# A change to a kernel

A Trainium2 kernel in raw Bass. Each change is traced through the code before it is run; then its result is given, and at the end why.

## The inputs

The reference program's inputs, by name, type and shape:

~~~text
dense_ctx: float32 [2048, 16]
ids: int32 [2048, 40]
tbl_0: float32 [1250, 32]
tbl_1: float32 [1250, 32]
tbl_2: float32 [125000, 32]
tbl_3: float32 [125000, 32]
tbl_4: float32 [125000, 32]
tbl_5: float32 [1250, 32]
tbl_6: float32 [1000, 32]
tbl_7: float32 [125000, 32]
tbl_8: float32 [12500, 32]
tbl_9: float32 [12500, 32]
tbl_10: float32 [1000, 32]
tbl_11: float32 [1250, 32]
tbl_12: float32 [125000, 32]
tbl_13: float32 [1250, 32]
tbl_14: float32 [12500, 32]
tbl_15: float32 [1250, 32]
tbl_16: float32 [12500, 32]
tbl_17: float32 [12500, 32]
tbl_18: float32 [1000, 32]
tbl_19: float32 [1000, 32]
tbl_20: float32 [1250, 32]
tbl_21: float32 [1000, 32]
tbl_22: float32 [125000, 32]
tbl_23: float32 [12500, 32]
tbl_24: float32 [12500, 32]
tbl_25: float32 [1250, 32]
tbl_26: float32 [1250, 32]
tbl_27: float32 [1000, 32]
tbl_28: float32 [1250, 32]
tbl_29: float32 [12500, 32]
tbl_30: float32 [1000, 32]
tbl_31: float32 [1250, 32]
tbl_32: float32 [12500, 32]
tbl_33: float32 [1000, 32]
tbl_34: float32 [1250, 32]
tbl_35: float32 [12500, 32]
tbl_36: float32 [1000, 32]
tbl_37: float32 [12500, 32]
tbl_38: float32 [1250, 32]
tbl_39: float32 [1250, 32]
W_top1: float32 [796, 512]
b_top1: float32 [512]
W_top2: float32 [512, 256]
b_top2: float32 [256]
W_top3: float32 [256, 1]
L0_rec_bilinear_matrices: float32 [780, 32, 32]
~~~

## The kernel

This version passes the check below.

~~~python
from contextlib import ExitStack
import numpy as np
import concourse.bass as bass
from concourse import mybir
P = 128
BATCH = 2048
FIELDS = 40
EMB = 32
DENSE = 16
HID1 = 512
HID2 = 256
CHUNK = 256
BT = CHUNK // P
CHUNKS = BATCH // CHUNK
PER = P // EMB
BLOCKS = FIELDS // PER
BCOLS = BT * P
GROUPS = [(I, J) for J in range(BLOCKS) for I in range(J + 1)]
NG = len(GROUPS)
FIRST = [J * (J + 1) // 2 for J in range(BLOCKS)]
def members(g):
    I, J = GROUPS[g]
    return range(PER if I < J else PER - 1)
PAIRS = [(PER * I + a, PER * J + s) for g, (I, J) in enumerate(GROUPS) for a in members(g) for s in range(PER)
         if PER * I + a < PER * J + s]
PLACE = {pair: n for n, pair in enumerate(PAIRS)}
WCOLS = (1 + len(PAIRS)) * EMB
PIECE = 30
PIECES = len(PAIRS) // PIECE
RAW = PIECE * EMB
RAW_RING = 4
ZK = 8
ZT = (NG + ZK - 1) // ZK
H1T = HID1 // P
H2T = HID2 // P
E_RING = 5
USES = BLOCKS // E_RING
ROWS_PER_BLOCK = PER * BT
FULL = 16
LEAD = 2
PROD_RING = 3
ALU = mybir.AluOpType
ACT = mybir.ActivationFunctionType
F32 = mybir.dt.float32
F32R = mybir.dt.float32r
I32 = mybir.dt.int32
assert len(PAIRS) == PIECE * PIECES and NG % ZK == ZK - 1 and DENSE == 4 * PER and CHUNKS % 2 == 0
def tile_end(g, a):
    I, J = GROUPS[g]
    return (PLACE[PER * I + a, PER * J + PER - 1] + 2) * EMB
def pieces_of_tile(g, a):
    return (tile_end(g, a) - EMB - 1) // RAW + 1
SPLIT_FIRST, SPLIT_TURNED, SPLIT_SPREAD = 4, 2, 4
SPLIT_AFTER = [0] * NG
for g, pieces in ((0, 2), (1, 2), (3, 2), (4, 2), (6, 1), (7, 1), (8, 1), (11, 1), (12, 1), (17, 1)):
    SPLIT_AFTER[g] = pieces
SPLIT_START = SPLIT_FIRST + SPLIT_TURNED + SPLIT_SPREAD
for g in range(22, NG, 2):
    SPLIT_AFTER[g] = min(1, PIECES - SPLIT_START - sum(SPLIT_AFTER))
SPLIT_BY = [SPLIT_START + sum(SPLIT_AFTER[:g]) for g in range(NG)]
assert all(SPLIT_BY[g] >= pieces_of_tile(g, members(g)[-1]) for g in range(NG))
assert SPLIT_BY[-1] + SPLIT_AFTER[-1] == PIECES
def spread_step(J, half):
    return FIRST[J] + min(1 + half, J)
def turn_step(J):
    return max(FIRST[J] - LEAD, spread_step(J - 1, 1) if J > 1 else 0)
def tails_group(J):
    return max(FIRST[J] - 1, 0)
NEXT_TURN = spread_step(BLOCKS - 1, 1) + 1
NEXT_SPREAD = [NEXT_TURN + 2, NEXT_TURN + 3]
NEXT_TAILS = NEXT_TURN + 1
assert NEXT_SPREAD[1] < NG
Z_TWICE = 3
def z_place(T, par):
    return T + Z_TWICE * par if T < Z_TWICE else T + Z_TWICE
def keep_step(T):
    return min((T + 1) * ZK, NG) + 1
MLP_ITEMS = H1T + H2T + 1
MLP_DEPTH = [ZT] * H1T + [H1T] * H2T + [H2T]
MLP_UNITS = [(n, k) for n in range(MLP_ITEMS) for k in range(MLP_DEPTH[n])]
def points():
    for step in range(NG):
        for J in range(1, BLOCKS):
            if turn_step(J) == step:
                yield "turn", J
            for half in range(2):
                if spread_step(J, half) == step:
                    yield "spread", J, half
        yield "step", step
def dealt(at, units):
    part, given = {}, 0
    for point in points():
        part[point] = units[given:given + at.get(point, 0)]
        given += at.get(point, 0)
    assert given == len(units)
    return part
def filled(at, total, steps):
    at = dict(at)
    for step in steps:
        at["step", step] = min(1, total - sum(at.values()))
    return at
MLP_PART = dealt(filled({("turn", 1): 2, ("spread", 1, 0): 2, ("spread", 1, 1): 2, ("turn", 2): 2,
                         ("spread", 2, 0): 1, ("spread", 2, 1): 1, ("turn", 3): 1, ("spread", 3, 0): 1, ("spread", 3, 1): 1},
                        len(MLP_UNITS), range(3, NG, 2)), MLP_UNITS)
LAST_PART = dealt(filled({("turn", 1): 3, ("spread", 1, 0): 3, ("spread", 1, 1): 2, ("turn", 2): 2, ("spread", 2, 0): 1,
                          ("spread", 2, 1): 1, ("turn", 3): 2, ("spread", 3, 0): 2, ("spread", 3, 1): 2, ("turn", 4): 2},
                         len(MLP_UNITS), range(2, NG, 2)), MLP_UNITS)
OWN_FROM = keep_step(Z_TWICE) + 5
EARLY = [(n, k) for k in range(ZT - 3) for n in range(2)]
EARLY_PART = dealt(filled({}, len(EARLY), range(OWN_FROM, NG, 2)), EARLY)
LATE = [(n, k) for k in range(ZT - 1) for n in range(H1T) if (n, k) not in EARLY]
for part in MLP_PART, LAST_PART:
    assert all(n >= H1T for step in range(keep_step(Z_TWICE), NG) for n, k in part["step", step])
assert not any(LAST_PART["step", step] for step in range(OWN_FROM, NG))
def build_tower(nc, t_ids, tables, t_m, t_w1, t_w2, t_cols, t_dense, t_ident, t_pick, t_spread, t_out):
    with ExitStack() as ctx:
        def sb(name, shape, dt=F32):
            return ctx.enter_context(nc.sbuf_tensor(name, shape, dt))
        def sem(name):
            return ctx.enter_context(nc.semaphore(name))
        W = sb("W", [P, WCOLS], F32R)
        S = sb("S", [P, FIELDS - 1, CHUNK], F32R)
        X = sb("X", [P, BLOCKS, CHUNK])
        E = sb("E", [P, E_RING, BT, PER * EMB])
        HL = sb("HL", [P, 2, 2, CHUNK], F32R)
        prod = sb("prod", [P, PROD_RING, PER, CHUNK])
        z = sb("z", [P, ZT + Z_TWICE, CHUNK])
        stage = sb("stage", [P, ZT * HID1 + H1T * HID2])
        cols = sb("cols", [P, H1T + 2 * H2T])
        dense = sb("dense", [P, CHUNK])
        idx = [sb(f"idx{p}", [P, BT * FIELDS], I32) for p in range(2)]
        ident = sb("ident", [P, P])
        pick = sb("pick", [P, 2 * EMB - PER])
        spread = sb("spread", [P, PER, P], F32R)
        h1 = sb("h1", [P, H1T, CHUNK])
        h2 = sb("h2", [P, H2T, CHUNK])
        y = sb("y", [1, CHUNK])
        b1, b2, w3 = cols[:, 0:H1T], cols[:, H1T:H1T + H2T], cols[:, H1T + H2T:]
        w1 = stage[:, 0:ZT * HID1].rearrange("p (t h) -> p t h", t=ZT)
        w2 = stage[:, ZT * HID1:].rearrange("p (t h) -> p t h", t=H1T)
        raw = [stage[:, s * RAW:(s + 1) * RAW] for s in range(RAW_RING)]
        assert RAW_RING * RAW <= ZT * HID1 + H1T * HID2
        spread_raw = prod[:, 0, :, 0:P]
        t_ps = ctx.enter_context(nc.psum_tensor("t_ps", [P, 2, PER, CHUNK], F32))
        turn_ps = ctx.enter_context(nc.psum_tensor("turn_ps", [P, 2 * CHUNK], F32))
        z_ps = ctx.enter_context(nc.psum_tensor("z_ps", [P, 2, 2 * CHUNK], F32))
        mlp_ps = ctx.enter_context(nc.psum_tensor("mlp_ps", [P, 2 * CHUNK], F32))
        consts_in = sem("consts_in")
        mlp_in = sem("mlp_in")
        raw_in = [sem(f"raw_in{s}") for s in range(RAW_RING)]
        idx_in = [sem(f"idx_in{p}") for p in range(2)]
        dense_in = sem("dense_in")
        gathered = [sem(f"gathered{s}") for s in range(E_RING)]
        slot_taken = sem("slot_taken")
        y_out = sem("y_out")
        y_free = sem("y_free")
        spread_ready = sem("spread_ready")
        heads_split = sem("heads_split")
        weights_split = sem("weights_split")
        turned = sem("turned")
        spread_done = sem("spread_done")
        turn_free = sem("turn_free")
        tails = sem("tails")
        t_ready = sem("t_ready")
        mul_done = sem("mul_done")
        summed = sem("summed")
        z_kept = sem("z_kept")
        z_last = sem("z_last")
        mlp_ready = sem("mlp_ready")
        mlp_kept = sem("mlp_kept")
        block = ctx.enter_context(nc.Block())
        @block.sync
        def _(sp):
            def load_ids(c, par):
                sp.dma_start(idx[par][:, :], t_ids[c]).then_inc(idx_in[par], FULL)
            def load_piece(n):
                s = n % RAW_RING
                if n >= RAW_RING:
                    sp.wait_ge(weights_split, n - RAW_RING + 1)
                sp.dma_start(raw[s], t_m[:, n * RAW:(n + 1) * RAW]).then_inc(raw_in[s], FULL)
            def load_dense(c):
                sp.dma_start(dense[:, :], t_dense[c]).then_inc(dense_in, FULL)
            def store_y(c):
                sp.wait_ge(mlp_kept, (c + 1) * MLP_ITEMS)
                sp.dma_start(t_out[c], y[:, :]).then_inc(y_out, FULL)
                sp.wait_ge(y_out, (c + 1) * FULL)
                sp.sem_inc(y_free, 1)
            load_ids(0, 0)
            sp.dma_start(spread_raw, t_spread).then_inc(consts_in, FULL)
            sp.dma_start(ident[:, :], t_ident).then_inc(consts_in, FULL)
            sp.dma_start(pick[:, :], t_pick).then_inc(consts_in, FULL)
            sp.dma_start(cols[:, :], t_cols).then_inc(consts_in, FULL)
            sp.sem_inc(y_free, 1)
            for n in range(RAW_RING):
                load_piece(n)
            load_ids(1, 1)
            load_dense(0)
            for n in range(RAW_RING, PIECES):
                load_piece(n)
            sp.wait_ge(weights_split, PIECES)
            sp.dma_start(w1, t_w1.rearrange("(t p) h -> p t h", p=P)).then_inc(mlp_in, FULL)
            sp.dma_start(w2, t_w2.rearrange("(t p) h -> p t h", p=P)).then_inc(mlp_in, FULL)
            with sp.Fori(0, CHUNKS // 2 - 1) as pair:
                for par in range(2):
                    c = 2 * pair + par
                    sp.wait_ge(turned, (c + 1) * BLOCKS)
                    load_ids(c + 2, par)
                    sp.wait_ge(z_last, c + 1)
                    load_dense(c + 1)
                    store_y(c)
            sp.wait_ge(z_last, CHUNKS - 1)
            load_dense(CHUNKS - 1)
            store_y(CHUNKS - 2)
            store_y(CHUNKS - 1)
            sp.wait_ge(y_out, CHUNKS * FULL)
        @block.gpsimd
        def _(pool):
            def gather_chunk(c, par, first):
                for J in range(BLOCKS):
                    if not first or J >= E_RING:
                        pool.wait_ge(turned, c * BLOCKS + J - E_RING + 1)
                        pool.sem_inc(slot_taken, 1)
                    for bt in range(BT):
                        for s in range(PER):
                            f = J * PER + s
                            pool.indirect_dma_start(
                                out=E[:, J % E_RING, bt, s * EMB:(s + 1) * EMB], out_offset=None,
                                in_=tables[f],
                                in_offset=bass.IndirectOffsetOnAxis(
                                    ap=idx[par][:, bt * FIELDS + f:bt * FIELDS + f + 1], axis=0),
                            ).then_inc(gathered[J % E_RING], FULL)
            for par in range(2):
                pool.wait_ge(idx_in[par], FULL)
                gather_chunk(par, par, par == 0)
            with pool.Fori(1, CHUNKS // 2) as pair:
                for par in range(2):
                    pool.wait_ge(idx_in[par], (pair + 1) * FULL)
                    pool.sem_inc(slot_taken, 1)
                    gather_chunk(2 * pair + par, par, False)
        @block.tensor
        def _(pe):
            def turn(c, J, first):
                pe.wait_ge(gathered[J % E_RING], (c * USES + J // E_RING + 1) * ROWS_PER_BLOCK * FULL)
                if not first:
                    pe.wait_ge(turn_free, c * 3 * BLOCKS + 3 * J)
                for bt in range(BT):
                    last = pe.transpose(turn_ps[:, bt * P:(bt + 1) * P], E[:, J % E_RING, bt, :], ident[:, :])
                last.then_inc(turned, 1)
            def spread_half(c, J, half):
                if half == 0:
                    pe.wait_ge(tails, c * BLOCKS + J + 1)
                pe.wait_ge(turn_free, c * 3 * BLOCKS + 3 * J + 1 + half)
                for n in range(2):
                    last = pe.matmul(turn_ps[:, n * CHUNK:(n + 1) * CHUNK], spread[:, 2 * half + n, :],
                                     HL[:, J % 2, half, :], start=True, stop=True)
                last.then_inc(spread_done, 1)
            def transform(c, g, first):
                I, J = GROUPS[g]
                if g >= 2:
                    pe.wait_ge(mul_done, c * NG + g - 1)
                if I == J:
                    pe.wait_ge(turn_free, c * 3 * BLOCKS + 3 * J + 3)
                if first:
                    pe.wait_ge(weights_split, pieces_of_tile(g, members(g)[-1]))
                for a in members(g):
                    end = tile_end(g, a)
                    last = pe.matmul(t_ps[:, g % 2, a, :], W[:, end - P:end], S[:, PER * I + a, :],
                                     start=True, stop=True)
                last.then_inc(t_ready, 1)
            def sum_pairs(c, g):
                T, k = g // ZK, g % ZK
                pe.wait_ge(mul_done, c * NG + g + 1)
                if k == 0 and T >= 2:
                    pe.wait_ge(z_kept, c * (ZT - 1) + T - 1)
                for a in members(g):
                    peers = [h for h in range(T * ZK, min((T + 1) * ZK, NG)) if a in members(h)]
                    last = pe.matmul(z_ps[a * EMB:(a + 1) * EMB, T % 2, 0:CHUNK],
                                     pick[:, EMB - PER - PER * k:2 * EMB - PER - PER * k],
                                     prod[:, g % PROD_RING, a, :], start=(g == peers[0]), stop=(g == peers[-1]))
                last.then_inc(summed, 1)
            def mlp_matmul(done, par, n, k):
                if n == 0 and k == 0:
                    pe.wait_ge(mlp_in, 2 * FULL)
                    pe.wait_ge(z_kept, done * (ZT - 1))
                if n == 0 and k == ZT - 1:
                    pe.wait_ge(z_last, done)
                if n > 0 and k == 0:
                    pe.wait_ge(mlp_kept, (done - 1) * MLP_ITEMS + n)
                if n < H1T:
                    out, weights, x = mlp_ps[:, 0:CHUNK], w1[:, k, n * P:(n + 1) * P], z[:, z_place(k, par), :]
                elif n < H1T + H2T:
                    m = n - H1T
                    out, weights, x = mlp_ps[:, 0:CHUNK], w2[:, k, m * P:(m + 1) * P], h1[:, k, :]
                else:
                    out, weights, x = mlp_ps[0:1, 0:CHUNK], w3[:, k:k + 1], h2[:, k, :]
                last = pe.matmul(out, weights, x, start=(k == 0), stop=(k == MLP_DEPTH[n] - 1))
                if k == MLP_DEPTH[n] - 1:
                    last.then_inc(mlp_ready, 1)
            def mlp_after(c, par, first, last, *point):
                if not first:
                    for n, k in (LAST_PART if last else MLP_PART)[point]:
                        mlp_matmul(c, 1 - par, n, k)
            def own_matmul(n, k):
                bank = mlp_ps if n < 2 else turn_ps
                if n % 2 == 0:
                    if k < ZT - 1:
                        pe.wait_ge(z_kept, (CHUNKS - 1) * (ZT - 1) + k + 1)
                    else:
                        pe.wait_ge(z_last, CHUNKS)
                last = pe.matmul(bank[:, n % 2 * CHUNK:(n % 2 + 1) * CHUNK], w1[:, k, n * P:(n + 1) * P],
                                 z[:, z_place(k, (CHUNKS - 1) % 2), :], start=(k == 0 and n % 2 == 0),
                                 stop=(k == ZT - 1), skip_group_check=True)
                if k == ZT - 1:
                    last.then_inc(mlp_ready, 1)
            def chunk(c, par, first=False, last=False):
                for step in range(NG + 2):
                    for J in range(1, BLOCKS):
                        if turn_step(J) == step:
                            turn(c, J, False)
                            mlp_after(c, par, first, last, "turn", J)
                        for half in range(2):
                            if spread_step(J, half) == step:
                                spread_half(c, J, half)
                                mlp_after(c, par, first, last, "spread", J, half)
                    if step == NEXT_TURN and not last:
                        turn(c + 1, 0, False)
                    for half in range(2):
                        if step == NEXT_SPREAD[half] and not last:
                            spread_half(c + 1, 0, half)
                    if step < NG:
                        transform(c, step, first)
                    if step >= 2:
                        sum_pairs(c, step - 2)
                    if step < NG:
                        mlp_after(c, par, first, last, "step", step)
                    if last and step == OWN_FROM:
                        pe.wait_ge(mlp_kept, c * MLP_ITEMS)
                    if last and step < NG:
                        for n, k in EARLY_PART["step", step]:
                            own_matmul(n, k)
                if not first and not last:
                    pe.wait_ge(mlp_kept, c * MLP_ITEMS)
            def last_mlp():
                pe.wait_ge(turn_free, CHUNKS * 3 * BLOCKS)
                for n, k in LATE + [(n, ZT - 1) for n in range(H1T)]:
                    own_matmul(n, k)
                for m in range(H2T):
                    for k in range(H1T):
                        if m == 0:
                            pe.wait_ge(mlp_kept, (CHUNKS - 1) * MLP_ITEMS + k + 1)
                        last = pe.matmul(t_ps[:, m, 0, :], w2[:, k, m * P:(m + 1) * P], h1[:, k, :],
                                         start=(k == 0), stop=(k == H1T - 1))
                    last.then_inc(mlp_ready, 1)
                for k in range(H2T):
                    pe.wait_ge(mlp_kept, (CHUNKS - 1) * MLP_ITEMS + H1T + k + 1)
                    last = pe.matmul(t_ps[0:1, 0, PER // 2, :], w3[:, k:k + 1], h2[:, k, :],
                                     start=(k == 0), stop=(k == H2T - 1))
                last.then_inc(mlp_ready, 1)
            pe.wait_ge(consts_in, 4 * FULL)
            pe.wait_ge(spread_ready, 1)
            turn(0, 0, True)
            for half in range(2):
                spread_half(0, 0, half)
            chunk(0, 0, first=True)
            with pe.Fori(0, CHUNKS // 2 - 1) as pair:
                chunk(2 * pair + 1, 1)
                chunk(2 * pair + 2, 0)
            chunk(CHUNKS - 1, 1, last=True)
            last_mlp()
        @block.scalar
        def _(act):
            def split_heads(n):
                s = n % RAW_RING
                act.wait_ge(raw_in[s], (n // RAW_RING + 1) * FULL)
                nc.scalar.activation(W[:, EMB + n * RAW:EMB + (n + 1) * RAW], raw[s], ACT.Copy).then_inc(heads_split, 1)
            def keep_turned(c, J):
                src = turn_ps[:, 0:CHUNK]
                act.wait_ge(turned, c * BLOCKS + J + 1)
                nc.scalar.activation(X[:, J, :], src, ACT.Copy)
                nc.scalar.activation(HL[0:P // 2, J % 2, 0, :], src[0:P // 2, :], ACT.Copy)
                nc.scalar.activation(HL[P // 2:P, J % 2, 1, :], src[P // 2:P, :], ACT.Copy).then_inc(turn_free, 1)
            def keep_spread(c, J, half):
                f = J * PER + 2 * half
                kept = min(f + 2, FIELDS - 1) - f
                act.wait_ge(spread_done, c * 2 * BLOCKS + 2 * J + half + 1)
                nc.scalar.activation(S[:, f:f + kept, :], turn_ps[:, 0:kept * CHUNK].rearrange(
                    "p (f b) -> p f b", f=kept), ACT.Copy).then_inc(turn_free, 1)
            def keep_z(c, par, T):
                act.wait_ge(summed, c * NG + (T + 1) * ZK)
                nc.scalar.activation(z[:, z_place(T, par), :], z_ps[:, T % 2, 0:CHUNK], ACT.Copy).then_inc(z_kept, 1)
            def keep_mlp(done, n):
                act.wait_ge(mlp_ready, (done - 1) * MLP_ITEMS + n + 1)
                if n < H1T:
                    out = nc.scalar.activation(h1[:, n, :], mlp_ps[:, 0:CHUNK], ACT.Relu, bias=b1[:, n:n + 1])
                elif n < H1T + H2T:
                    m = n - H1T
                    out = nc.scalar.activation(h2[:, m, :], mlp_ps[:, 0:CHUNK], ACT.Relu, bias=b2[:, m:m + 1])
                else:
                    act.wait_ge(y_free, done)
                    out = nc.scalar.activation(y[:, :], mlp_ps[0:1, 0:CHUNK], ACT.Copy)
                out.then_inc(mlp_kept, 1)
            def keep_mlp_after(c, first, last, *point):
                if not first:
                    for n, k in (LAST_PART if last else MLP_PART)[point]:
                        if k == MLP_DEPTH[n] - 1:
                            keep_mlp(c, n)
            def keep_last_mlp():
                base = (CHUNKS - 1) * MLP_ITEMS
                for n in range(H1T):
                    act.wait_ge(mlp_ready, base + n // 2 * 2 + 2)
                    src = (mlp_ps if n < 2 else turn_ps)[:, n % 2 * CHUNK:(n % 2 + 1) * CHUNK]
                    nc.scalar.activation(h1[:, n, :], src, ACT.Relu, bias=b1[:, n:n + 1]).then_inc(mlp_kept, 1)
                for m in range(H2T):
                    act.wait_ge(mlp_ready, base + H1T + m + 1)
                    nc.scalar.activation(h2[:, m, :], t_ps[:, m, 0, :], ACT.Relu, bias=b2[:, m:m + 1]).then_inc(mlp_kept, 1)
                act.wait_ge(mlp_ready, base + MLP_ITEMS)
                act.wait_ge(y_free, CHUNKS)
                nc.scalar.activation(y[:, :], t_ps[0:1, 0, PER // 2, :], ACT.Copy).then_inc(mlp_kept, 1)
            def chunk(c, par, first=False, last=False):
                for step in range(NG + 2):
                    for J in range(1, BLOCKS):
                        if turn_step(J) == step:
                            keep_turned(c, J)
                            keep_mlp_after(c, first, last, "turn", J)
                        for half in range(2):
                            if spread_step(J, half) == step:
                                keep_spread(c, J, half)
                                keep_mlp_after(c, first, last, "spread", J, half)
                    if step == NEXT_TURN and not last:
                        keep_turned(c + 1, 0)
                    for half in range(2):
                        if step == NEXT_SPREAD[half] and not last:
                            keep_spread(c + 1, 0, half)
                    for T in range(ZT - 1):
                        if keep_step(T) == step:
                            keep_z(c, par, T)
                    if step < NG:
                        keep_mlp_after(c, first, last, "step", step)
                        if first:
                            for n in range(SPLIT_BY[step], SPLIT_BY[step] + SPLIT_AFTER[step]):
                                split_heads(n)
            act.wait_ge(consts_in, 4 * FULL)
            nc.scalar.activation(spread[:, :, :], spread_raw, ACT.Copy).then_inc(spread_ready, 1)
            for n in range(SPLIT_FIRST):
                split_heads(n)
            keep_turned(0, 0)
            for n in range(SPLIT_FIRST, SPLIT_FIRST + SPLIT_TURNED):
                split_heads(n)
            for half in range(2):
                keep_spread(0, 0, half)
            for n in range(SPLIT_FIRST + SPLIT_TURNED, SPLIT_START):
                split_heads(n)
            chunk(0, 0, first=True)
            with act.Fori(0, CHUNKS // 2 - 1) as pair:
                chunk(2 * pair + 1, 1)
                chunk(2 * pair + 2, 0)
            chunk(CHUNKS - 1, 1, last=True)
            keep_last_mlp()
        @block.vector
        def _(dve):
            def split_tails(n):
                part = slice(EMB + n * RAW, EMB + (n + 1) * RAW)
                dve.wait_ge(heads_split, n + 1)
                nc.vector.tensor_tensor(W[P // 2:P, part], raw[n % RAW_RING][P // 2:P, :], W[P // 2:P, part].bitcast(F32),
                                        ALU.subtract).then_inc(weights_split, 1)
            def take_tails(c, J):
                dve.wait_ge(turn_free, c * 3 * BLOCKS + 3 * J + 1)
                low, high = slice(0, P // 2), slice(P // 2, P)
                nc.vector.tensor_tensor(HL[high, J % 2, 0, :], X[low, J, :], HL[low, J % 2, 0, :].bitcast(F32),
                                        ALU.subtract)
                nc.vector.tensor_tensor(HL[low, J % 2, 1, :], X[high, J, :], HL[high, J % 2, 1, :].bitcast(F32),
                                        ALU.subtract).then_inc(tails, 1)
            def multiply(c, g):
                J, n = GROUPS[g][1], len(members(g))
                dve.wait_ge(t_ready, c * NG + g + 1)
                if g >= PROD_RING:
                    dve.wait_ge(summed, c * NG + g - PROD_RING + 1)
                nc.vector.tensor_tensor(prod[:, g % PROD_RING, 0:n, :], t_ps[:, g % 2, 0:n, :],
                                        X[:, J, :].unsqueeze(1).broadcast_to([P, n, CHUNK]),
                                        ALU.mult).then_inc(mul_done, 1)
            def chunk(c, par, first=False, last=False):
                for g in range(NG):
                    for J in range(1, BLOCKS):
                        if tails_group(J) == g:
                            take_tails(c, J)
                    if g == NEXT_TAILS and not last:
                        take_tails(c + 1, 0)
                    multiply(c, g)
                    if first:
                        for n in range(SPLIT_BY[g], SPLIT_BY[g] + SPLIT_AFTER[g]):
                            split_tails(n)
                dve.wait_ge(summed, (c + 1) * NG)
                dve.wait_ge(dense_in, (c + 1) * FULL)
                nc.vector.tensor_tensor(z[:, z_place(ZT - 1, par), :], z_ps[:, (ZT - 1) % 2, 0:CHUNK], dense[:, :],
                                        ALU.add).then_inc(z_last, 1)
            nc.vector.memset(W[:, 0:EMB].bitcast(F32), 0.0)
            for n in range(SPLIT_FIRST):
                split_tails(n)
            take_tails(0, 0)
            for n in range(SPLIT_FIRST, SPLIT_START):
                split_tails(n)
            chunk(0, 0, first=True)
            with dve.Fori(0, CHUNKS // 2 - 1) as pair:
                chunk(2 * pair + 1, 1)
                chunk(2 * pair + 2, 0)
            chunk(CHUNKS - 1, 1, last=True)
def pair_index(i, j):
    return i * FIELDS - i * (i + 1) // 2 + j - i - 1
def laid_out(inputs):
    ids = np.asarray(inputs["ids"]).reshape(CHUNKS, BT, P, FIELDS).transpose(0, 2, 1, 3)
    arrays = {"ids": np.ascontiguousarray(ids.reshape(CHUNKS, P, BT * FIELDS))}
    for f in range(FIELDS):
        arrays[f"tbl_{f}"] = np.ascontiguousarray(inputs[f"tbl_{f}"])
    M = np.asarray(inputs["L0_rec_bilinear_matrices"])
    W1 = np.asarray(inputs["W_top1"])
    pairs = FIELDS * (FIELDS - 1) // 2
    m = np.stack([M[pair_index(i, j)] for i, j in PAIRS], axis=1)
    w1 = np.zeros((ZT * P, HID1), W1.dtype)
    for g, (I, J) in enumerate(GROUPS):
        for a in members(g):
            for s in range(PER):
                if PER * I + a < PER * J + s:
                    w1[g // ZK * P + EMB * a + PER * (g % ZK) + s] = W1[pair_index(PER * I + a, PER * J + s)]
    x = np.asarray(inputs["dense_ctx"])
    dense = np.zeros((CHUNKS, P, CHUNK), x.dtype)
    for r in range(DENSE):
        row = EMB * (r // PER) + PER * (NG % ZK) + r % PER
        w1[(ZT - 1) * P + row] = W1[pairs + r]
        dense[:, row, :] = x[:, r].reshape(CHUNKS, CHUNK)
    arrays["m"] = np.concatenate([m.reshape(EMB, len(PAIRS) * EMB)] * PER)
    arrays["w1"] = w1
    arrays["dense"] = dense
    arrays["w2"] = np.ascontiguousarray(inputs["W_top2"])
    arrays["cols"] = np.concatenate([np.asarray(inputs[key]).reshape(-1, P) for key in ("b_top1", "b_top2", "W_top3")]).T.copy()
    arrays["ident"] = np.eye(P, dtype=np.float32)
    pick = np.zeros((P, 2 * EMB - PER), np.float32)
    spread = np.zeros((P, PER, P), np.float32)
    for r in range(P):
        pick[r, EMB - PER + r // EMB] = 1
        quadrant, row = divmod(r, EMB)
        for s in range(PER):
            if quadrant % 2 == s % 2:
                head = (quadrant < 2) == (s < 2)
                for q in (0, 2) if head else (1, 3):
                    spread[r, s, q * EMB + row] = 1
    arrays["pick"] = pick
    arrays["spread"] = spread
    return arrays
def kernel(**inputs):
    import concourse.bacc as bacc
    from concourse.bass_utils import run_bass_kernel_spmd
    nc = bacc.Bacc("TRN2", target_bir_lowering=False, num_devices=1)
    arrays = laid_out(inputs)
    ap = {name: nc.dram_tensor(f"in_{name}", a.shape, mybir.dt.from_np(a.dtype), kind="ExternalInput").ap()
          for name, a in arrays.items()}
    out = nc.dram_tensor("out_y", (CHUNKS, 1, CHUNK), F32, kind="ExternalOutput").ap()
    build_tower(nc, ap["ids"], [ap[f"tbl_{f}"] for f in range(FIELDS)], ap["m"], ap["w1"], ap["w2"],
                ap["cols"], ap["dense"], ap["ident"], ap["pick"], ap["spread"], out)
    result = run_bass_kernel_spmd(nc, [{f"in_{name}": a for name, a in arrays.items()}], core_ids=[0])
    return np.asarray(result.results[0]["out_y"]).reshape(BATCH, 1)
~~~

## The check

Each version is built for the chip and then run in the instruction-level simulator with its race detector on. The run must end, and the outputs must be finite and agree with the reference within bounds. A version can fail by a data race, a semaphore race, a deadlock, NaN or inf, wrong values, a read of memory that it has not written, or a refusal by the build. The simulator fills memory that was never written with NaN and refuses most reads of bytes that still belong to an earlier tile.

## Change 1, to the kernel above

~~~diff
--- before.py
+++ after.py
@@ -21,6 +21,10 @@
 def members(g):
     I, J = GROUPS[g]
     return range(PER if I < J else PER - 1)
+HOT = 6
+ORDER = [HOT] + [f for f in range(1, HOT)] + [0] + [f for f in range(HOT + 1, FIELDS)]
+HOT_T = 8
+HOT_RING = 2
 PAIRS = [(PER * I + a, PER * J + s) for g, (I, J) in enumerate(GROUPS) for a in members(g) for s in range(PER)
          if PER * I + a < PER * J + s]
 PLACE = {pair: n for n, pair in enumerate(PAIRS)}
@@ -35,16 +39,23 @@
 H2T = HID2 // P
 E_RING = 5
 USES = BLOCKS // E_RING
-ROWS_PER_BLOCK = PER * BT
 FULL = 16
 LEAD = 2
 PROD_RING = 3
+X_RING = 3
+X_SLOT = [J % X_RING for J in range(BLOCKS - 2)] + [0, 2]
 ALU = mybir.AluOpType
 ACT = mybir.ActivationFunctionType
 F32 = mybir.dt.float32
 F32R = mybir.dt.float32r
 I32 = mybir.dt.int32
 assert len(PAIRS) == PIECE * PIECES and NG % ZK == ZK - 1 and DENSE == 4 * PER and CHUNKS % 2 == 0
+def gathered_fields(J):
+    return range(1 if J == 0 else 0, PER)
+def landed(c, J):
+    peers = [K for K in range(BLOCKS) if K % E_RING == J % E_RING]
+    counts = [len(gathered_fields(K)) * BT for K in peers]
+    return c * sum(counts) + sum(counts[:peers.index(J) + 1])
 def tile_end(g, a):
     I, J = GROUPS[g]
     return (PLACE[PER * I + a, PER * J + PER - 1] + 2) * EMB
@@ -69,7 +80,9 @@
 NEXT_TURN = spread_step(BLOCKS - 1, 1) + 1
 NEXT_SPREAD = [NEXT_TURN + 2, NEXT_TURN + 3]
 NEXT_TAILS = NEXT_TURN + 1
-assert NEXT_SPREAD[1] < NG
+HOT_STEP = [FIRST[BLOCKS - 1] + 1 + k for k in range(HOT_T)]
+HOT_KEEP = HOT_STEP[-1] + 1
+assert NEXT_SPREAD[1] < NG and HOT_KEEP < NG
 Z_TWICE = 3
 def z_place(T, par):
     return T + Z_TWICE * par if T < Z_TWICE else T + Z_TWICE
@@ -101,7 +114,7 @@
     return at
 MLP_PART = dealt(filled({("turn", 1): 2, ("spread", 1, 0): 2, ("spread", 1, 1): 2, ("turn", 2): 2,
                          ("spread", 2, 0): 1, ("spread", 2, 1): 1, ("turn", 3): 1, ("spread", 3, 0): 1, ("spread", 3, 1): 1},
-                        len(MLP_UNITS), range(3, NG, 2)), MLP_UNITS)
+                        len(MLP_UNITS), [*range(3, keep_step(Z_TWICE), 2), *range(keep_step(Z_TWICE), HOT_STEP[0])]), MLP_UNITS)
 LAST_PART = dealt(filled({("turn", 1): 3, ("spread", 1, 0): 3, ("spread", 1, 1): 2, ("turn", 2): 2, ("spread", 2, 0): 1,
                           ("spread", 2, 1): 1, ("turn", 3): 2, ("spread", 3, 0): 2, ("spread", 3, 1): 2, ("turn", 4): 2},
                          len(MLP_UNITS), range(2, NG, 2)), MLP_UNITS)
@@ -109,10 +122,12 @@
 EARLY = [(n, k) for k in range(ZT - 3) for n in range(2)]
 EARLY_PART = dealt(filled({}, len(EARLY), range(OWN_FROM, NG, 2)), EARLY)
 LATE = [(n, k) for k in range(ZT - 1) for n in range(H1T) if (n, k) not in EARLY]
+assert not any(MLP_PART["step", step] for step in range(HOT_STEP[0], NG))
 for part in MLP_PART, LAST_PART:
     assert all(n >= H1T for step in range(keep_step(Z_TWICE), NG) for n, k in part["step", step])
 assert not any(LAST_PART["step", step] for step in range(OWN_FROM, NG))
-def build_tower(nc, t_ids, tables, t_m, t_w1, t_w2, t_cols, t_dense, t_ident, t_pick, t_spread, t_out):
+def build_tower(nc, t_ids, tables, t_m, t_w1, t_w2, t_cols, t_dense, t_ident, t_pick, t_spread, t_hot_table,
+                t_hot_ids, t_hot_rows, t_out):
     with ExitStack() as ctx:
         def sb(name, shape, dt=F32):
             return ctx.enter_context(nc.sbuf_tensor(name, shape, dt))
@@ -120,7 +135,7 @@
             return ctx.enter_context(nc.semaphore(name))
         W = sb("W", [P, WCOLS], F32R)
         S = sb("S", [P, FIELDS - 1, CHUNK], F32R)
-        X = sb("X", [P, BLOCKS, CHUNK])
+        X = sb("X", [P, X_RING, CHUNK])
         E = sb("E", [P, E_RING, BT, PER * EMB])
         HL = sb("HL", [P, 2, 2, CHUNK], F32R)
         prod = sb("prod", [P, PROD_RING, PER, CHUNK])
@@ -135,12 +150,17 @@
         h1 = sb("h1", [P, H1T, CHUNK])
         h2 = sb("h2", [P, H2T, CHUNK])
         y = sb("y", [1, CHUNK])
+        hot_table = sb("hot_table", [P, HOT_T, P], F32R)
+        hot_ids = sb("hot_ids", [P, CHUNK], I32)
+        hot_rows = sb("hot_rows", [P, HOT_T + 1])
+        hot = sb("hot", [P, HOT_RING, CHUNK], F32R)
         b1, b2, w3 = cols[:, 0:H1T], cols[:, H1T:H1T + H2T], cols[:, H1T + H2T:]
         w1 = stage[:, 0:ZT * HID1].rearrange("p (t h) -> p t h", t=ZT)
         w2 = stage[:, ZT * HID1:].rearrange("p (t h) -> p t h", t=H1T)
         raw = [stage[:, s * RAW:(s + 1) * RAW] for s in range(RAW_RING)]
         assert RAW_RING * RAW <= ZT * HID1 + H1T * HID2
         spread_raw = prod[:, 0, :, 0:P]
+        hot_raw = prod[:, 1, 0, :].rearrange("p (t e) -> p t e", t=HOT_T)
         t_ps = ctx.enter_context(nc.psum_tensor("t_ps", [P, 2, PER, CHUNK], F32))
         turn_ps = ctx.enter_context(nc.psum_tensor("turn_ps", [P, 2 * CHUNK], F32))
         z_ps = ctx.enter_context(nc.psum_tensor("z_ps", [P, 2, 2 * CHUNK], F32))
@@ -149,12 +169,20 @@
         mlp_in = sem("mlp_in")
         raw_in = [sem(f"raw_in{s}") for s in range(RAW_RING)]
         idx_in = [sem(f"idx_in{p}") for p in range(2)]
+        hot_ids_in = sem("hot_ids_in")
         dense_in = sem("dense_in")
         gathered = [sem(f"gathered{s}") for s in range(E_RING)]
+        blanked = sem("blanked")
         slot_taken = sem("slot_taken")
         y_out = sem("y_out")
         y_free = sem("y_free")
         spread_ready = sem("spread_ready")
+        hot_heads = sem("hot_heads")
+        hot_split = sem("hot_split")
+        hot_squared = sem("hot_squared")
+        hot_ready = sem("hot_ready")
+        hot_used = sem("hot_used")
+        hot_kept = sem("hot_kept")
         heads_split = sem("heads_split")
         weights_split = sem("weights_split")
         turned = sem("turned")
@@ -180,12 +208,17 @@
                 sp.dma_start(raw[s], t_m[:, n * RAW:(n + 1) * RAW]).then_inc(raw_in[s], FULL)
             def load_dense(c):
                 sp.dma_start(dense[:, :], t_dense[c]).then_inc(dense_in, FULL)
+            def load_hot_ids(c):
+                sp.dma_start(hot_ids[:, :], t_hot_ids[c]).then_inc(hot_ids_in, FULL)
             def store_y(c):
                 sp.wait_ge(mlp_kept, (c + 1) * MLP_ITEMS)
                 sp.dma_start(t_out[c], y[:, :]).then_inc(y_out, FULL)
                 sp.wait_ge(y_out, (c + 1) * FULL)
                 sp.sem_inc(y_free, 1)
             load_ids(0, 0)
+            load_hot_ids(0)
+            sp.dma_start(hot_rows[:, :], t_hot_rows).then_inc(consts_in, FULL)
+            sp.dma_start(hot_raw, t_hot_table).then_inc(consts_in, FULL)
             sp.dma_start(spread_raw, t_spread).then_inc(consts_in, FULL)
             sp.dma_start(ident[:, :], t_ident).then_inc(consts_in, FULL)
             sp.dma_start(pick[:, :], t_pick).then_inc(consts_in, FULL)
@@ -197,6 +230,8 @@
             load_dense(0)
             for n in range(RAW_RING, PIECES):
                 load_piece(n)
+            sp.wait_ge(hot_ready, HOT_T)
+            load_hot_ids(1)
             sp.wait_ge(weights_split, PIECES)
             sp.dma_start(w1, t_w1.rearrange("(t p) h -> p t h", p=P)).then_inc(mlp_in, FULL)
             sp.dma_start(w2, t_w2.rearrange("(t p) h -> p t h", p=P)).then_inc(mlp_in, FULL)
@@ -205,6 +240,8 @@
                     c = 2 * pair + par
                     sp.wait_ge(turned, (c + 1) * BLOCKS)
                     load_ids(c + 2, par)
+                    sp.wait_ge(hot_ready, (c + 2) * HOT_T)
+                    load_hot_ids(c + 2)
                     sp.wait_ge(z_last, c + 1)
                     load_dense(c + 1)
                     store_y(c)
@@ -220,8 +257,10 @@
                     if not first or J >= E_RING:
                         pool.wait_ge(turned, c * BLOCKS + J - E_RING + 1)
                         pool.sem_inc(slot_taken, 1)
+                    if J == 0:
+                        pool.memset(E[:, 0, :, 0:EMB], 0.0).then_inc(blanked, 1)
                     for bt in range(BT):
-                        for s in range(PER):
+                        for s in gathered_fields(J):
                             f = J * PER + s
                             pool.indirect_dma_start(
                                 out=E[:, J % E_RING, bt, s * EMB:(s + 1) * EMB], out_offset=None,
@@ -240,7 +279,9 @@
         @block.tensor
         def _(pe):
             def turn(c, J, first):
-                pe.wait_ge(gathered[J % E_RING], (c * USES + J // E_RING + 1) * ROWS_PER_BLOCK * FULL)
+                pe.wait_ge(gathered[J % E_RING], landed(c, J) * FULL)
+                if J == 0:
+                    pe.wait_ge(blanked, c + 1)
                 if not first:
                     pe.wait_ge(turn_free, c * 3 * BLOCKS + 3 * J)
                 for bt in range(BT):
@@ -250,7 +291,7 @@
                 if half == 0:
                     pe.wait_ge(tails, c * BLOCKS + J + 1)
                 pe.wait_ge(turn_free, c * 3 * BLOCKS + 3 * J + 1 + half)
-                for n in range(2):
+                for n in range(1 if J == half == 0 else 0, 2):
                     last = pe.matmul(turn_ps[:, n * CHUNK:(n + 1) * CHUNK], spread[:, 2 * half + n, :],
                                      HL[:, J % 2, half, :], start=True, stop=True)
                 last.then_inc(spread_done, 1)
@@ -258,6 +299,8 @@
                 I, J = GROUPS[g]
                 if g >= 2:
                     pe.wait_ge(mul_done, c * NG + g - 1)
+                if g == 0:
+                    pe.wait_ge(hot_kept, c + 1)
                 if I == J:
                     pe.wait_ge(turn_free, c * 3 * BLOCKS + 3 * J + 3)
                 if first:
@@ -282,6 +325,7 @@
                 if n == 0 and k == 0:
                     pe.wait_ge(mlp_in, 2 * FULL)
                     pe.wait_ge(z_kept, done * (ZT - 1))
+                    pe.wait_ge(hot_kept, done + 1)
                 if n == 0 and k == ZT - 1:
                     pe.wait_ge(z_last, done)
                 if n > 0 and k == 0:
@@ -300,6 +344,10 @@
                 if not first:
                     for n, k in (LAST_PART if last else MLP_PART)[point]:
                         mlp_matmul(c, 1 - par, n, k)
+            def hot_matmul(c, k):
+                pe.wait_ge(hot_ready, c * HOT_T + k + 1)
+                pe.matmul(mlp_ps[:, 0:CHUNK], hot_table[:, k, :], hot[:, k % HOT_RING, :], start=(k == 0),
+                          stop=(k == HOT_T - 1)).then_inc(hot_used, 1)
             def own_matmul(n, k):
                 bank = mlp_ps if n < 2 else turn_ps
                 if n % 2 == 0:
@@ -333,13 +381,15 @@
                         sum_pairs(c, step - 2)
                     if step < NG:
                         mlp_after(c, par, first, last, "step", step)
+                    if step == HOT_STEP[0] and not first and not last:
+                        pe.wait_ge(mlp_kept, c * MLP_ITEMS)
+                    if step in HOT_STEP and not last:
+                        hot_matmul(c + 1, HOT_STEP.index(step))
                     if last and step == OWN_FROM:
                         pe.wait_ge(mlp_kept, c * MLP_ITEMS)
                     if last and step < NG:
                         for n, k in EARLY_PART["step", step]:
                             own_matmul(n, k)
-                if not first and not last:
-                    pe.wait_ge(mlp_kept, c * MLP_ITEMS)
             def last_mlp():
                 pe.wait_ge(turn_free, CHUNKS * 3 * BLOCKS)
                 for n, k in LATE + [(n, ZT - 1) for n in range(H1T)]:
@@ -356,7 +406,10 @@
                     last = pe.matmul(t_ps[0:1, 0, PER // 2, :], w3[:, k:k + 1], h2[:, k, :],
                                      start=(k == 0), stop=(k == H2T - 1))
                 last.then_inc(mlp_ready, 1)
-            pe.wait_ge(consts_in, 4 * FULL)
+            pe.wait_ge(consts_in, 6 * FULL)
+            pe.wait_ge(hot_split, 1)
+            for k in range(HOT_T):
+                hot_matmul(0, k)
             pe.wait_ge(spread_ready, 1)
             turn(0, 0, True)
             for half in range(2):
@@ -376,15 +429,28 @@
             def keep_turned(c, J):
                 src = turn_ps[:, 0:CHUNK]
                 act.wait_ge(turned, c * BLOCKS + J + 1)
-                nc.scalar.activation(X[:, J, :], src, ACT.Copy)
+                nc.scalar.activation(X[:, X_SLOT[J], :], src, ACT.Copy)
                 nc.scalar.activation(HL[0:P // 2, J % 2, 0, :], src[0:P // 2, :], ACT.Copy)
                 nc.scalar.activation(HL[P // 2:P, J % 2, 1, :], src[P // 2:P, :], ACT.Copy).then_inc(turn_free, 1)
             def keep_spread(c, J, half):
-                f = J * PER + 2 * half
-                kept = min(f + 2, FIELDS - 1) - f
+                skipped = 1 if J == half == 0 else 0
+                f, end = J * PER + 2 * half + skipped, min(J * PER + 2 * half + 2, FIELDS - 1)
                 act.wait_ge(spread_done, c * 2 * BLOCKS + 2 * J + half + 1)
-                nc.scalar.activation(S[:, f:f + kept, :], turn_ps[:, 0:kept * CHUNK].rearrange(
-                    "p (f b) -> p f b", f=kept), ACT.Copy).then_inc(turn_free, 1)
+                src = turn_ps[:, skipped * CHUNK:(skipped + end - f) * CHUNK].rearrange("p (f b) -> p f b", f=end - f)
+                nc.scalar.activation(S[:, f:end, :], src, ACT.Copy).then_inc(turn_free, 1)
+            def make_hot(c, k, first):
+                if k == 0:
+                    act.wait_ge(hot_ids_in, (c + 1) * FULL)
+                if not first or k >= HOT_RING:
+                    act.wait_ge(hot_used, c * HOT_T + k - HOT_RING + 1)
+                tile = hot[:, k % HOT_RING, :]
+                nc.scalar.activation(tile, hot_ids[:, :], ACT.Square, bias=hot_rows[:, k:k + 1]).then_inc(hot_squared, 1)
+                act.wait_ge(hot_squared, c * HOT_T + k + 1)
+                nc.scalar.activation(tile, tile.bitcast(F32), ACT.Relu, scale=-1.0,
+                                     bias=hot_rows[:, HOT_T:HOT_T + 1]).then_inc(hot_ready, 1)
+            def keep_hot(c):
+                act.wait_ge(hot_used, (c + 1) * HOT_T)
+                nc.scalar.activation(S[:, 0, :], mlp_ps[:, 0:CHUNK], ACT.Copy).then_inc(hot_kept, 1)
             def keep_z(c, par, T):
                 act.wait_ge(summed, c * NG + (T + 1) * ZK)
                 nc.scalar.activation(z[:, z_place(T, par), :], z_ps[:, T % 2, 0:CHUNK], ACT.Copy).then_inc(z_kept, 1)
@@ -436,11 +502,21 @@
                             keep_z(c, par, T)
                     if step < NG:
                         keep_mlp_after(c, first, last, "step", step)
+                        if step + HOT_RING in HOT_STEP and not last:
+                            make_hot(c + 1, HOT_STEP.index(step + HOT_RING), False)
+                        if step == HOT_KEEP and not last:
+                            keep_hot(c + 1)
                         if first:
                             for n in range(SPLIT_BY[step], SPLIT_BY[step] + SPLIT_AFTER[step]):
                                 split_heads(n)
-            act.wait_ge(consts_in, 4 * FULL)
+            act.wait_ge(consts_in, 6 * FULL)
+            for q in (0, 2):
+                head = nc.scalar.activation(hot_table[:, :, q * EMB:(q + 1) * EMB], hot_raw, ACT.Copy)
+            head.then_inc(hot_heads, 1)
             nc.scalar.activation(spread[:, :, :], spread_raw, ACT.Copy).then_inc(spread_ready, 1)
+            for k in range(HOT_T):
+                make_hot(0, k, True)
+            keep_hot(0)
             for n in range(SPLIT_FIRST):
                 split_heads(n)
             keep_turned(0, 0)
@@ -466,9 +542,9 @@
             def take_tails(c, J):
                 dve.wait_ge(turn_free, c * 3 * BLOCKS + 3 * J + 1)
                 low, high = slice(0, P // 2), slice(P // 2, P)
-                nc.vector.tensor_tensor(HL[high, J % 2, 0, :], X[low, J, :], HL[low, J % 2, 0, :].bitcast(F32),
+                nc.vector.tensor_tensor(HL[high, J % 2, 0, :], X[low, X_SLOT[J], :], HL[low, J % 2, 0, :].bitcast(F32),
                                         ALU.subtract)
-                nc.vector.tensor_tensor(HL[low, J % 2, 1, :], X[high, J, :], HL[high, J % 2, 1, :].bitcast(F32),
+                nc.vector.tensor_tensor(HL[low, J % 2, 1, :], X[high, X_SLOT[J], :], HL[high, J % 2, 1, :].bitcast(F32),
                                         ALU.subtract).then_inc(tails, 1)
             def multiply(c, g):
                 J, n = GROUPS[g][1], len(members(g))
@@ -476,7 +552,7 @@
                 if g >= PROD_RING:
                     dve.wait_ge(summed, c * NG + g - PROD_RING + 1)
                 nc.vector.tensor_tensor(prod[:, g % PROD_RING, 0:n, :], t_ps[:, g % 2, 0:n, :],
-                                        X[:, J, :].unsqueeze(1).broadcast_to([P, n, CHUNK]),
+                                        X[:, X_SLOT[J], :].unsqueeze(1).broadcast_to([P, n, CHUNK]),
                                         ALU.mult).then_inc(mul_done, 1)
             def chunk(c, par, first=False, last=False):
                 for g in range(NG):
@@ -494,6 +570,11 @@
                 nc.vector.tensor_tensor(z[:, z_place(ZT - 1, par), :], z_ps[:, (ZT - 1) % 2, 0:CHUNK], dense[:, :],
                                         ALU.add).then_inc(z_last, 1)
             nc.vector.memset(W[:, 0:EMB].bitcast(F32), 0.0)
+            dve.wait_ge(hot_heads, 1)
+            for q in (0, 2):
+                tail = nc.vector.tensor_tensor(hot_table[:, :, (q + 1) * EMB:(q + 2) * EMB], hot_raw,
+                                               hot_table[:, :, q * EMB:(q + 1) * EMB].bitcast(F32), ALU.subtract)
+            tail.then_inc(hot_split, 1)
             for n in range(SPLIT_FIRST):
                 split_tails(n)
             take_tails(0, 0)
@@ -507,20 +588,22 @@
 def pair_index(i, j):
     return i * FIELDS - i * (i + 1) // 2 + j - i - 1
 def laid_out(inputs):
-    ids = np.asarray(inputs["ids"]).reshape(CHUNKS, BT, P, FIELDS).transpose(0, 2, 1, 3)
+    ids = np.asarray(inputs["ids"])[:, ORDER].reshape(CHUNKS, BT, P, FIELDS).transpose(0, 2, 1, 3)
     arrays = {"ids": np.ascontiguousarray(ids.reshape(CHUNKS, P, BT * FIELDS))}
-    for f in range(FIELDS):
+    for f in ORDER[1:]:
         arrays[f"tbl_{f}"] = np.ascontiguousarray(inputs[f"tbl_{f}"])
     M = np.asarray(inputs["L0_rec_bilinear_matrices"])
     W1 = np.asarray(inputs["W_top1"])
     pairs = FIELDS * (FIELDS - 1) // 2
-    m = np.stack([M[pair_index(i, j)] for i, j in PAIRS], axis=1)
+    m = np.stack([M[pair_index(ORDER[i], ORDER[j])] if ORDER[i] < ORDER[j] else M[pair_index(ORDER[j], ORDER[i])].T
+                  for i, j in PAIRS], axis=1)
     w1 = np.zeros((ZT * P, HID1), W1.dtype)
     for g, (I, J) in enumerate(GROUPS):
         for a in members(g):
             for s in range(PER):
                 if PER * I + a < PER * J + s:
-                    w1[g // ZK * P + EMB * a + PER * (g % ZK) + s] = W1[pair_index(PER * I + a, PER * J + s)]
+                    w1[g // ZK * P + EMB * a + PER * (g % ZK) + s] = W1[
+                        pair_index(*sorted((ORDER[PER * I + a], ORDER[PER * J + s])))]
     x = np.asarray(inputs["dense_ctx"])
     dense = np.zeros((CHUNKS, P, CHUNK), x.dtype)
     for r in range(DENSE):
@@ -532,6 +615,15 @@
     arrays["dense"] = dense
     arrays["w2"] = np.ascontiguousarray(inputs["W_top2"])
     arrays["cols"] = np.concatenate([np.asarray(inputs[key]).reshape(-1, P) for key in ("b_top1", "b_top2", "W_top3")]).T.copy()
+    table = np.asarray(inputs[f"tbl_{HOT}"])
+    padded = np.zeros((HOT_T * P, EMB), table.dtype)
+    padded[:len(table)] = table
+    arrays["hot_table"] = np.ascontiguousarray(padded.reshape(HOT_T, P, EMB).transpose(1, 0, 2))
+    hot_ids = np.asarray(inputs["ids"])[:, HOT].reshape(CHUNKS, 1, CHUNK)
+    arrays["hot_ids"] = np.ascontiguousarray(np.broadcast_to(hot_ids, (CHUNKS, P, CHUNK)))
+    hot_rows = np.ones((P, HOT_T + 1), np.float32)
+    hot_rows[:, :HOT_T] = -np.arange(HOT_T * P).reshape(HOT_T, P).T
+    arrays["hot_rows"] = hot_rows
     arrays["ident"] = np.eye(P, dtype=np.float32)
     pick = np.zeros((P, 2 * EMB - PER), np.float32)
     spread = np.zeros((P, PER, P), np.float32)
@@ -554,7 +646,8 @@
     ap = {name: nc.dram_tensor(f"in_{name}", a.shape, mybir.dt.from_np(a.dtype), kind="ExternalInput").ap()
           for name, a in arrays.items()}
     out = nc.dram_tensor("out_y", (CHUNKS, 1, CHUNK), F32, kind="ExternalOutput").ap()
-    build_tower(nc, ap["ids"], [ap[f"tbl_{f}"] for f in range(FIELDS)], ap["m"], ap["w1"], ap["w2"],
-                ap["cols"], ap["dense"], ap["ident"], ap["pick"], ap["spread"], out)
+    build_tower(nc, ap["ids"], [None] + [ap[f"tbl_{f}"] for f in ORDER[1:]], ap["m"], ap["w1"], ap["w2"],
+                ap["cols"], ap["dense"], ap["ident"], ap["pick"], ap["spread"],
+                ap["hot_table"], ap["hot_ids"], ap["hot_rows"], out)
     result = run_bass_kernel_spmd(nc, [{f"in_{name}": a for name, a in arrays.items()}], core_ids=[0])
     return np.asarray(result.results[0]["out_y"]).reshape(BATCH, 1)
~~~

### Trace

**Step 1. The diff in order.**
- Constants: `HOT = 6`, `ORDER`, `HOT_T = 8`, `HOT_RING = 2`. `X_RING = 3`, `X_SLOT = [0,1,2,0,1,2,0,1,0,2]`.
- `gathered_fields` and `landed` replace `ROWS_PER_BLOCK`. `HOT_STEP` is 46..53, `HOT_KEEP` 54.
- `MLP_PART` is filled densely from step 33 to 42.
- SBUF: `X` shrinks; `hot_table`, `hot_ids`, `hot_rows`, `hot` are new; `hot_raw` lies in `prod` slot 1.
- New semaphores: `hot_ids_in`, `blanked`, `hot_heads`, `hot_split`, `hot_squared`, `hot_ready`, `hot_used`, `hot_kept`.
- Sync: six constant DMAs, `load_hot_ids`.
- Pool: memset of `E[:, 0, :, 0:EMB]`, one gather fewer per `bt` in block 0.
- PE: `landed`, `blanked`, a shortened first spread, `hot_kept` waits, `hot_matmul` into `mlp_ps`; the end-of-chunk `mlp_kept` wait moves to step 46.
- ACT: `X_SLOT`, a skipped column, `make_hot`, `keep_hot`. DVE: `X_SLOT`, tails of the hot table.
- Host: permutation, transposed matrices, hot arrays.

**Step 2. SBUF space.** Bytes per partition: W 99,968; S 39,936; X 3,072; E 5,120; HL 4,096; prod 12,288; z 10,240; stage 18,432; cols 32; dense 1,024; idx 640; ident 512; pick 240; spread 2,048; h1 4,096; h2 2,048; y 1,024. That makes 204,816. The new tensors add 4,096 + 1,024 + 36 + 2,048, giving 212,020. The Trainium skill's SBUF page leaves about 208 KiB, 212,992 bytes. The old total was 211,984, so growth is 36 bytes plus padding, and it fits. PSUM stays at 4+1+2+1 = 8 banks.

**Step 3. Can a three-slot X be overwritten early?** Turn steps for J=1..9 are 0, 2, 5, 8, 13, 19, 26, 34, 43. J=3 takes slot 0 after group 0; at step 5 PE has passed `transform(4)`, which waited for three multiplies. J=8 takes slot 0 from J=6, last group 27; by step 34 PE has waited for 32 multiplies. J=9 takes slot 2 from J=5, last group 20. The tight case is the next chunk's J=0 at step 48, taking slot 0 from J=8, last group 44. `transform(47)` waited for `mul_done` at 46, so groups through 45 are finished, and ACT follows PE through `turned`. J=1 and J=2 of the next chunk take slots 1 and 2 from J=7 and J=9; `sum_pairs(c, 54)` closes those. `take_tails` precedes the multiplies on DVE.

**Step 4. Gather counts and the blanked column.** Slot 0 holds J=0 and J=5, with 6 and 8 gathers. `landed(0,0)=6`, `landed(0,5)=14`, `landed(1,0)=20`; other slots give 8 and 16. The memset for chunk c>0 follows `turned >= 10c-4`, which is block 5 of the previous chunk. Block 5's gathers rewrite these columns only after `turned` passes block 0, and PE waited on `blanked, c + 1` before that transpose. The gathers beside the memset hit other columns. The zero X rows matter only for s=0 of block 0, never a valid second field, so `w1` holds zeros there and nothing is NaN.

**Step 5. Spread of block 0.** With J=half=0 only n=1 runs, into columns 256..511. `skipped=1`, `f=1`, `end=2`; the source is exactly 256:512. J=9 half 1 gives f=38, end=39. No unwritten PSUM is read. `S[:, 0, :]` comes only from `keep_hot`, and its first reader waits on `hot_kept, c + 1`.

**Step 6. Startup.** `consts_in` receives 6 increments of 16, and PE and ACT wait for all. ACT writes heads to columns 0:32 and 64:96; DVE, after `hot_heads`, writes 32:64 and 96:128, so every column is written. Its two SBUF inputs both start at partition 0. `make_hot(0,2)` waits for `hot_used >= 1`; PE supplies it after `hot_split`, which needs only `hot_heads`. No cycle. `prod` slot 1 is overwritten by `multiply(0,1)`, after all reads of `hot_raw`.

**Step 7. The one-hot values.** `Square` of id minus row gives 0 or at least 1; `Relu(1 - x)` gives 1 or 0. The read-after-write on ACT is closed by `act.wait_ge(hot_squared, c * HOT_T + k + 1)`. Integer input and a `[P,1]` fp32 bias suit ACT. The matmul yields head, tail, head, tail by quadrant, matching `spread`'s layout for S. All four matmul operands involved are written as F32R.

**Step 8. Hot ring and ids.** `make_hot(c,0)` waits for `hot_used >= 8c-1`, meaning k=6 of the previous chunk left slot 0; k=1 needs 8c. `load_hot_ids(c+2)` follows `hot_ready >= 8(c+2)`, after all reads of chunk c+1's ids. Does `load_hot_ids(1)` arrive? It follows all `load_piece` calls. PIECES is 26, SPLIT_START 10, listed splits 14, then steps 22 and 24; all are split by step 24, while ACT asks at step 44.

**Step 9. Step-wise deadlock.** ACT's `make_hot` for k runs at step 44+k and waits for matmul k-2, at PE step 44+k, once k is at least 2. PE's matmul k at step 46+k needs ACT step 44+k. At step 48 PE turns block 0 after ACT's step 47 spread; at step 50 it needs tails from DVE group 49, which needs ACT step 48. `keep_hot` at 54 needs PE step 53. Nothing points backward.

**Step 10. `mlp_ps` sharing and the new deal.** Units total 28+8+2 = 38. Thirteen sit at turn/spread points and fifteen at steps 3..31, exactly the 28 first-layer units; ten fill steps 33..42. ACT's z overwrite at step 33 waits for PE sums issued after those reads. Step 46 waits for `mlp_kept` at 7c before hot matmul 0. In chunk 0 the bank was released by the g=0 `hot_kept` wait. After `keep_hot(c+1)`, the next writer waits for `hot_kept >= done + 1`, with done=c+1, the right count. The last chunk needs 8 and gets 8. The removed end wait is covered by this chain.

**Step 11. S[0] reuse.** The last reader in a chunk is group 45, issued before the step 53 matmul. The PE page says matmuls complete in program order, so `hot_used` covers it.

**Step 12. Host.** Positions 0 and 6 swap. When ORDER[i] > ORDER[j] the matrix is transposed, which preserves the bilinear value; `sorted` picks the same W1 row. Row k*128+p agrees between `hot_rows` and the transposed table. Table 6 has 1,000 rows; the padding line requires at most 1,024.

**Step 13. Weighing.** No fault was followed to an end. The riskiest new access is the block 0 overwrite of X slot 0 at step 48, closed by `pe.wait_ge(mul_done, c * NG + g - 1)`. Remaining doubt lies in the thin SBUF margin. The forecast is a pass.

Verdict before the run: it passes the check (chance of passing: 86 in 100).

### Result

The version passed the check.

## Why change 1 passed

A near version failed with a data race:

~~~text
RaceCondition: Single-core race (core 0)
READ(hot) without proper synchronization with prior op WRITE(hot) which is Activation instruction #4, but this READ is only synchronized with Activation instructions through #0.
Prior Instruction I-4782 : ACT Activation wait:S[hot_ids_in]>=16 out=[dt.float32r@hot_set:[[512, 128], [1, 256]]] in=[dt.int32@hot_ids_set:[[256, 128], [1, 256]], dt.float32@hot_rows_set:[[9, 128], [1, 1]], 1, 0] func=ActivationFunctionType.Square 
[cut]
~~~

From that version to this one:

~~~diff
--- before.py
+++ after.py
@@ -180,4 +180,5 @@
         hot_heads = sem("hot_heads")
         hot_split = sem("hot_split")
+        hot_squared = sem("hot_squared")
         hot_ready = sem("hot_ready")
         hot_used = sem("hot_used")
@@ -438,13 +439,12 @@
                 src = turn_ps[:, skipped * CHUNK:(skipped + end - f) * CHUNK].rearrange("p (f b) -> p f b", f=end - f)
                 nc.scalar.activation(S[:, f:end, :], src, ACT.Copy).then_inc(turn_free, 1)
-            def make_hot(c, k):
+            def make_hot(c, k, first):
                 if k == 0:
                     act.wait_ge(hot_ids_in, (c + 1) * FULL)
-                if isinstance(c, int) and c == 0 and k < HOT_RING:
-                    pass
-                else:
+                if not first or k >= HOT_RING:
                     act.wait_ge(hot_used, c * HOT_T + k - HOT_RING + 1)
                 tile = hot[:, k % HOT_RING, :]
-                nc.scalar.activation(tile, hot_ids[:, :], ACT.Square, bias=hot_rows[:, k:k + 1])
+                nc.scalar.activation(tile, hot_ids[:, :], ACT.Square, bias=hot_rows[:, k:k + 1]).then_inc(hot_squared, 1)
+                act.wait_ge(hot_squared, c * HOT_T + k + 1)
                 nc.scalar.activation(tile, tile.bitcast(F32), ACT.Relu, scale=-1.0,
                                      bias=hot_rows[:, HOT_T:HOT_T + 1]).then_inc(hot_ready, 1)
@@ -504,5 +504,5 @@
                         keep_mlp_after(c, first, last, "step", step)
                         if step + HOT_RING in HOT_STEP and not last:
-                            make_hot(c + 1, HOT_STEP.index(step + HOT_RING))
+                            make_hot(c + 1, HOT_STEP.index(step + HOT_RING), False)
                         if step == HOT_KEEP and not last:
                             keep_hot(c + 1)
@@ -516,5 +516,5 @@
             nc.scalar.activation(spread[:, :, :], spread_raw, ACT.Copy).then_inc(spread_ready, 1)
             for k in range(HOT_T):
-                make_hot(0, k)
+                make_hot(0, k, True)
             keep_hot(0)
             for n in range(SPLIT_FIRST):
~~~

`make_hot` is where ordering is easiest to lose. `Square` writes `tile`, and the following `Relu` reads and rewrites the same bytes, both on the Activation engine. The passing version puts `.then_inc(hot_squared, 1)` on the `Square` and `act.wait_ge(hot_squared, c * HOT_T + k + 1)` before the `Relu`.

The near version had neither line. Its message names `READ(hot)` against `WRITE(hot)` by the `Square` I-4782, and says the read is synchronized with Activation instructions only through #0. The reading instruction is cut, but the added lines only order the `Relu` after the `Square`, and with them the run passes, which points to the `Relu`. The `first` argument gives the same startup exemption as the old `isinstance` test and does not bear on the race.

The deciding rule comes from the message: the checker does not take program order on the Activation engine as ordering a read after a write. The Trainium skill's VectorE page supports it: it reports same-engine stale reads measured on VectorE, with one ScalarE case, an accumulator output used as the next `scale`. This exact pair on a chip is not run.

The ring reuse is held by the `hot_used` wait, the shared bank by `hot_kept` and the step 46 `mlp_kept` wait, and the smaller `X` by `pe.wait_ge(mul_done, c * NG + g - 1)`, except that slot 2, which block 2 of the next chunk takes from block 9, is held by `pe.wait_ge(mul_done, c * NG + g + 1)` in `sum_pairs`.

The trace in hindsight. The forecast was right. Step 7 decided it: it quoted the `hot_squared` wait and named the read-after-write it closes. Step 13 nevertheless ranked the `X` slot 0 overwrite as riskiest, whereas the near run broke at the `hot` tile. Recounted: 212,020 bytes, turn steps 0 to 43, `landed` 6, 14 and 20, 38 units split 13, 15 and 10, and all 26 pieces dealt by step 24. The result settles the doubt left: the SBUF total fits.

To carry over. When a change adds two back-to-back instructions on one engine other than PE where the second reads what the first wrote, check that a wait or an explicit drain orders the second after the first, and that a wait's count can be met only once the first has finished, on every trip.
